# A change to a kernel

A Trainium2 kernel in raw Bass. Each change is traced through the code before it is run; then its result is given, and at the end why.

## The inputs

From the reference program:

~~~python
kernel_name = 'mk_conv_preact_d2_conv_nhwc256_r4_dc814e'
~~~

The reference program's inputs, by name, type and shape:

~~~text
x: float32 [32, 32, 32, 64]
L0_conv_q: float32 [2, 16]
L0_conv_Wk: float32 [64, 32]
L0_conv_Wv: float32 [64, 32]
L0_conv_Wmlp: float32 [32, 4]
L0_conv_alpha: float32 []
L0_conv_We: float32 [4, 3, 3, 64, 64]
L0_conv_be: float32 [4, 64]
L1_conv_t_in_w: float32 [256, 64]
L1_conv_t_conv_w: float32 [128, 4]
L1_conv_t_conv_b: float32 [128]
L1_conv_t_xproj_w: float32 [36, 128]
L1_conv_t_dt_w: float32 [128, 4]
L1_conv_t_dt_b: float32 [128]
L1_conv_t_A_log: float32 [128, 16]
L1_conv_t_D: float32 [128]
L1_conv_t_out_w: float32 [64, 128]
L1_conv_d_in_w: float32 [256, 64]
L1_conv_d_conv_w: float32 [128, 4]
L1_conv_d_conv_b: float32 [128]
L1_conv_d_xproj_w: float32 [36, 128]
L1_conv_d_dt_w: float32 [128, 4]
L1_conv_d_dt_b: float32 [128]
L1_conv_d_A_log: float32 [128, 16]
L1_conv_d_D: float32 [128]
L1_conv_d_out_w: float32 [64, 128]
~~~

## The kernel

This version passes the check below. Parts that the changes do not touch are left out, as marked.

~~~python
from contextlib import ExitStack
import concourse.bass as bass
from concourse import mybir
IMAGES, SIDE, CH = 32, 32, 64
HEADS, DIM_HEAD, EXPERTS, STEPS = 2, 16, 4, 3
PIX = SIDE * SIDE // 2
ROWS2 = SIDE // 2
INNER, STATES, TAPS = 128, 16, 4
SEQS = PIX // SIDE
UNITS = IMAGES * 4
MAIN, ANTI = 3 * 128, 3 * 64
PHASES = 2 * STEPS
def build(nc, x_in, wk, q, wvT, wmlp, alpha, we, be, mamba_w, out, mid_x, mid_n):
    f32, bf16 = mybir.dt.float32, mybir.dt.bfloat16
    ACT, ALU = mybir.ActivationFunctionType, mybir.AluOpType
    X = mybir.AxisListType.X
    ctx = ExitStack()
    def sb(name, shape, dt=f32):
        return ctx.enter_context(nc.sbuf_tensor(name, shape, dt))
    def sem(name):
        return ctx.enter_context(nc.semaphore(name))
    with ctx:
        ident = sb("ident", [128, 128])
# ... lines 24 to 27 left out
        select = sb("select", [128, 2 * STATES, 128], bf16)
# ... lines 29 to 48 left out
        wd = [sb(f"wd{m}", [128, 1]) for m in range(2)]
        wo = [sb(f"wo{m}", [128, CH]) for m in range(2)]
# ... lines 51 to 66 left out
        with ExitStack() as setup_ctx:
            p_setup = [setup_ctx.enter_context(nc.psum_tensor(f"p_setup{i}", [128, 512], f32)) for i in range(4)]
            block = setup_ctx.enter_context(nc.Block())
            @block.sync
            def _(sp):
                for dst, src in loads:
                    sp.dma_start(dst, src).then_inc(weights_loaded, 16)
                sp.wait_ge(weights_loaded, 16 * len(loads))
            @block.gpsimd
            def _(pool):
                def place(ap, fill, base, pattern, count):
                    nc.gpsimd.affine_select(out=ap, in_=ap, compare_op=ALU.not_equal, fill=fill, base=base,
                                            pattern=pattern, channel_multiplier=1).then_inc(const_built, 1)
                    pool.wait_ge(const_built, count)
                pool.wait_ge(const_memset, 5)
                place(ident[:], 1.0, 0, [[-1, 128]], 1)
                place(neg_swap[:, 0:64], -1.0, -64, [[-1, 64]], 2)
                place(neg_swap[:, 64:128], -1.0, 0, [[-1, 64]], 3)
                n = 3
                for off in (0, 1, 64, 65):
                    n += 1
                    place(group_mean[:].rearrange("p (a g k) -> p a g k", a=2, k=2), 0.25, -off,
                          [[0, 2], [-2, 32], [0, 2]], n)
                for off in (0, 64, 96):
                    n += 1
                    place(select[:], 1.0, -off, [[-1, 2 * STATES], [0, 128]], n)
            @block.vector
            def _(dve):
                nc.vector.memset(ident[:], 0.0).then_inc(const_memset, 1)
                nc.vector.memset(neg_swap[:], 0.0).then_inc(const_memset, 1)
                nc.vector.memset(group_mean[:], 0.0).then_inc(const_memset, 1)
                nc.vector.memset(select[:], 0.0).then_inc(const_memset, 1)
                nc.vector.memset(ones[:], 1.0).then_inc(const_memset, 1)
                nc.vector.memset(same_par[:], 0.0).then_inc(dve_chain, 1)
                nc.vector.memset(tie[:], 0.0).then_inc(dve_chain, 1)
                dve.wait_ge(dve_chain, 2)
                nc.vector.memset(same_par[0:64, 0:64], 1.0)
                nc.vector.memset(same_par[64:128, 64:128], 1.0).then_inc(dve_chain, 1)
                for e in range(1, EXPERTS):
                    nc.vector.memset(tie[:, e, 0:e], 1.0).then_inc(dve_chain, 1)
                dve.wait_ge(weights_loaded, 16 * len(loads))
                nc.vector.tensor_tensor(wk_sb[:], wk_sb[:], q_sb[:], ALU.mult).then_inc(dve_chain, 1)
                dve.wait_ge(dve_chain, 7)
                nc.vector.reduce_sum(kq[:], wk_sb[:].rearrange("p (n d) -> p n d", n=HEADS), X).then_inc(dve_chain, 1)
                dve.wait_ge(dve_chain, 8)
                for n in range(HEADS):
                    nc.vector.tensor_scalar(score_w[:, n, :], same_par[:], kq[:, n:n + 1], DIM_HEAD ** -0.5,
                                            ALU.mult, ALU.mult)
                nc.vector.tensor_scalar(gain[:, 2:3], gain[:, 0:1], 0.0, None, ALU.max).then_inc(dve_chain, 1)
                dve.wait_ge(dve_chain, 9)
                dve.wait_ge(gain_act, 3)
                nc.vector.tensor_tensor(gain[:, 3:4], gain[:, 1:2], gain[:, 2:3], ALU.add)
                dve.wait_ge(small_products, 4)
                for n in range(HEADS):
                    nc.vector.tensor_copy(route_w[:, n, :], p_setup[n][:, 0:EXPERTS])
                dve.wait_ge(a_exp, 2)
                for m in range(2):
                    nc.vector.tensor_copy(wdt[m][:], p_setup[2 + m][:, 0:128])
                    nc.vector.tensor_scalar(wa[m][:], wa[m][:], -1.0, None, ALU.mult)
            @block.scalar
            def _(act):
                act.wait_ge(weights_loaded, 16 * len(loads))
                nc.scalar.activation(gain[:, 1:2], gain[:, 0:1], ACT.Abs).then_inc(gain_act, 1)
                act.wait_ge(gain_act, 1)
                nc.scalar.activation(gain[:, 1:2], gain[:, 1:2], ACT.Exp, scale=-1.0).then_inc(gain_act, 1)
                act.wait_ge(gain_act, 2)
                nc.scalar.activation(gain[:, 1:2], gain[:, 1:2], ACT.Ln, bias=1.0).then_inc(gain_act, 1)
                for m in range(2):
                    nc.scalar.activation(wa[m][:], wa[m][:], ACT.Exp).then_inc(a_exp, 1)
            @block.tensor
            def _(pe):
                pe.wait_ge(weights_loaded, 16 * len(loads))
                for n in range(HEADS):
                    nc.tensor.matmul(p_setup[n][:, 0:EXPERTS], wv_sb[:, n, :], wmlp_sb[:, n, :],
                                     start=True, stop=True).then_inc(small_products, 1)
                for m in range(2):
                    nc.tensor.matmul(p_setup[2 + m][:, 0:128], wdt_in[m][:], wdt_out[m][:],
                                     start=True, stop=True).then_inc(small_products, 1)
        stage1(nc, x_in, mid_x, mid_n, dict(
            neg_swap=neg_swap, ones=ones, group_mean=group_mean, tie=tie, score_w=score_w, route_w=route_w,
# ... lines 147 to 149 left out
def stage1(nc, x_in, mid_x, mid_n, c):
    f32 = mybir.dt.float32
    ACT, ALU = mybir.ActivationFunctionType, mybir.AluOpType
    X = mybir.AxisListType.X
    BODIES = IMAGES // 4
    LINKS = 190
    ctx = ExitStack()
    with ctx:
        def sb(name, shape, dt=f32):
            return ctx.enter_context(nc.sbuf_tensor(name, shape, dt))
        def sem(name):
            return ctx.enter_context(nc.semaphore(name))
# ... lines 162 to 183 left out
        parts = sb("parts", [128, 2 * HEADS * EXPERTS + 2 * HEADS])
        NP = 2 * HEADS * EXPERTS
# ... lines 186 to 200 left out
        p_score = [ctx.enter_context(nc.psum_tensor(f"p_score{a}", [128, HEADS, 512], f32)) for a in range(2)]
        p_conv = [ctx.enter_context(nc.psum_tensor(f"p_conv{a}", [128, 512], f32)) for a in range(2)]
        p_small = ctx.enter_context(nc.psum_tensor("p_small", [128, 512], f32))
        P_SWAP, P_SUM, P_MEAN, P_VAR = (slice(0, 4), slice(16, 16 + NP + 4), slice(64, 66), slice(80, 82))
# ... lines 205 to 243 left out
        def _(sp):
            fetched, done = (loaded_x, loaded_y), (stored_x, stored_y)
            def fetch(body, g):
                for a in range(2):
                    sp.dma_start(x0[g][a][:], x_in[4 * body + 2 * g + a]).then_inc(fetched[g], 16)
            def store(body, g):
                sp.wait_ge(x_out, 2 * body + g + 1)
                for a in range(2):
                    sp.dma_start(mid_x[4 * body + 2 * g + a], x1[g][a][:]).then_inc(done[g], 16)
                    sp.dma_start(mid_n[4 * body + 2 * g + a], xn[g][a][:]).then_inc(done[g], 16)
            for g in range(2):
                fetch(0, g)
            with sp.Fori(0, BODIES - 1) as i:
                for g in range(2):
                    store(i, g)
                    sp.wait_ge(done[g], 64 * i + 64)
                    fetch(i + 1, g)
            for g in range(2):
                store(BODIES - 1, g)
                sp.wait_ge(done[g], 64 * BODIES)
        @block.tensor
        def _(pe):
            def group_sums(n):
                pe.wait_ge(gn_mean_in, n + 1)
                nc.tensor.matmul(p_small[:, P_MEAN], c["group_mean"][:], moments[:, :, 0],
                                 start=True, stop=True).then_inc(gn_mean, 1)
                pe.wait_ge(gn_var_in, n + 1)
                nc.tensor.matmul(p_small[:, P_VAR], c["group_mean"][:], gn[:, 2, :],
                                 start=True, stop=True).then_inc(gn_var, 1)
            def score(i, k):
                g, t = k % 2, k // 2
                for a in range(2):
# ... lines 276 to 279 left out
                    for n in range(HEADS):
                        mm = nc.tensor.matmul(p_score[a][:, n, :], c["score_w"][:, n, :], xc[g][a][:],
                                              start=True, stop=True)
                    mm.then_inc(score_done, 1)
            def swap(i, k):
                pe.wait_ge(top_ready, i * PHASES + k + 1)
                nc.tensor.matmul(p_small[:, P_SWAP], c["neg_swap"][:], top[:].rearrange("p a n -> p (a n)"),
                                 start=True, stop=True).then_inc(swap_done, 1)
            def total(i, k):
                pe.wait_ge(parts_ready, i * PHASES + k + 1)
                nc.tensor.matmul(p_small[:, P_SUM], c["ones"][:], parts[:],
                                 start=True, stop=True).then_inc(sum_done, 1)
            def conv(i, k, a):
                g = k % 2
                P = i * PHASES + k
# ... lines 295 to 302 left out
                for w, src in ((w_main, padded), (w_anti, shifted)):
                    for dx in range(3):
                        mm = nc.tensor.matmul(p_conv[a][:], w[g][a][:, dx, :], src[g][a][:, :, dx:dx + SIDE],
                                              start=(n == 0), stop=(n == 5))
                        n += 1
                mm.then_inc(conv_done, 1)
            with pe.Fori(0, BODIES) as i:
                group_sums(4 * i)
# ... lines 311 to 326 left out
        def _(act):
            def group_root(n):
                act.wait_ge(gn_v, n + 1)
                nc.scalar.activation(gn[:, 4, :], gn[:, 3, :], ACT.Ln).then_inc(gn_ln, 1)
                act.wait_ge(gn_ln, n + 1)
                nc.scalar.activation(gn[:, 5, :], gn[:, 4, :], ACT.Exp, scale=-0.5).then_inc(gn_rs, 1)
            def step_out(i, k):
                g = k % 2
                for a in range(2):
                    act.wait_ge(conv_done, (i * PHASES + k) * 2 + a + 1)
                    nc.scalar.activation(xc[g][a][:], p_conv[a][:], ACT.Identity,
                                         bias=bias[g][:, a:a + 1]).then_inc(x_step, 1)
            nc.scalar.preload_act_table_set("natural_log_exp_and_others")
            with act.Fori(0, BODIES) as i:
                group_root(4 * i)
                group_root(4 * i + 1)
                for k in range(PHASES):
                    P = i * PHASES + k
                    act.wait_ge(neg_top_ready, P + 1)
                    for a in range(2):
                        for n in range(HEADS):
                            ex = nc.scalar.activation(attn[a][:, n, :], p_score[a][:, n, :], ACT.Exp,
                                                      bias=neg_top[:, a, n:n + 1],
                                                      accum_out=parts[:, NP + 2 * a + n:NP + 2 * a + n + 1])
                        ex.then_inc(exp_done, 1)
                    act.wait_ge(wexp_in, P + 1)
                    nc.scalar.activation(prob[:], logit[:], ACT.Exp, scale=1.0 / 1.5).then_inc(wexp_done, 1)
                    if 1 <= k <= PHASES - 2:
                        step_out(i, k - 1)
                    act.wait_ge(wsel_ready, P + 1)
                    for a in range(2):
                        act.wait_ge(w_ready, 2 * P + a + 1)
                        nc.scalar.mul(mix0[a][:], c["we"][:, 0, :], wsel[:, a, 0:1])
                        nc.scalar.mul(mix1[a][:], c["we"][:, 1, :], wsel[:, a, 1:2]).then_inc(mix01, 1)
                group_root(4 * i + 2)
                group_root(4 * i + 3)
        @block.gpsimd
        def _(pool):
            for g in range(2):
                for a in range(2):
                    nc.gpsimd.memset(w_anti[g][a][:], 0.0).then_inc(zeroed, 1)
                    nc.gpsimd.memset(shifted[g][a][:], 0.0).then_inc(zeroed, 1)
            pool.wait_ge(zeroed, 8)
            nc.gpsimd.memset(pool_scrap[:], 0.0).then_inc(w_ready, 2)
            nc.gpsimd.memset(pool_scrap2[:], 0.0).then_inc(shifted_ready, 2)
            with pool.Fori(0, BODIES) as i:
                for k in range(PHASES):
                    g, P = k % 2, i * PHASES + k
                    for a in range(2):
                        pool.wait_ge(mix_ready, 2 * P + a + 1)
                        nc.gpsimd.tensor_tensor(w_main[g][a][:].rearrange("p d c -> p (d c)"), mix0[a][:, 0:MAIN],
                                                mix1[a][:, 0:MAIN], ALU.add).then_inc(w_main_done, 1)
                        pool.wait_ge(w_main_done, 2 * P + a + 1)
                        for par in range(2):
                            rows, cols = slice(64 * par, 64 * par + 64), slice(64 - 64 * par, 128 - 64 * par)
                            nc.gpsimd.tensor_tensor(
                                w_anti[g][a][rows, :, cols],
                                mix0[a][rows, MAIN:].rearrange("p (d c) -> p d c", d=3),
                                mix1[a][rows, MAIN:].rearrange("p (d c) -> p d c", d=3),
                                ALU.add).then_inc((w_even_done, w_ready)[par], 1)
                            pool.wait_ge((w_even_done, w_ready)[par], 2 * P + a + 1 + 2 * par)
                    for a in range(2):
                        pool.wait_ge(modul_ready, 2 * P + a + 1)
                        m3 = modul[a][:].rearrange("p (j w) -> p j w", j=ROWS2)
                        x3 = xc[g][a][:].rearrange("p (j w) -> p j w", j=ROWS2)
                        nc.gpsimd.tensor_tensor(shifted[g][a][0:64, 0:ROWS2 - 1, 1:SIDE + 1], m3[0:64, 1:, :],
                                                x3[0:64, 1:, :], ALU.mult).then_inc(shifted_even_done, 1)
                        pool.wait_ge(shifted_even_done, 2 * P + a + 1)
                        nc.gpsimd.tensor_tensor(shifted[g][a][64:128, 1:ROWS2, 1:SIDE + 1], m3[64:128, :ROWS2 - 1, :],
                                                x3[64:128, :ROWS2 - 1, :], ALU.mult).then_inc(shifted_ready, 1)
                        if a == 0 or k < PHASES - 1:
                            pool.wait_ge(shifted_ready, 2 * P + a + 3)
        @block.vector
        def _(dve):
# ... lines 401 to 437 left out
            def phase(i, k):
                g, t = k % 2, k // 2
                P = i * PHASES + k
# ... lines 441 to 458 left out
                for a in range(2):
                    pt = nc.vector.tensor_tensor(
                        parts[:, 8 * a:8 * a + 8].rearrange("p (n e) -> p n e", n=HEADS), c["route_w"][:],
                        pooled[:, 2 * a:2 * a + 2].unsqueeze(2).broadcast_to([128, HEADS, EXPERTS]), ALU.mult)
                pt.then_inc(parts_ready, 1)
                dve.wait_ge(sum_done, P + 1)
                chain(nc.vector.reciprocal(r[:], p_small[:, 16 + NP:16 + NP + 4]))
                nc.vector.tensor_scalar(kmap[:], r[:], float(CH * PIX), c["gain"][:, 3:4], ALU.mult, ALU.mult)
                chain(nc.vector.tensor_tensor(
                    logit_n[:].rearrange("p a n e -> p (a n) e"), p_small[:, 16:16 + NP].rearrange("p (m e) -> p m e", e=4),
                    r[:].unsqueeze(2).broadcast_to([128, 4, EXPERTS]), ALU.mult))
                chain(nc.vector.tensor_tensor(logit[:], logit_n[:, :, 0, :], logit_n[:, :, 1, :], ALU.add))
                chain(nc.vector.scalar_tensor_tensor(logit[:], logit[:], float(CH), allowed[g][:], ALU.mult, ALU.mult))
                chain(nc.vector.tensor_tensor(logit[:], logit[:], penalty[g][:], ALU.add))
                chain(nc.vector.reduce_max(col[:, 0, :], logit[:], X))
                def per_image(j):
                    return col[:, j, :].unsqueeze(2).broadcast_to([128, 2, EXPERTS])
# ... lines 476 to 493 left out
                for a in range(2):
# ... lines 495 to 499 left out
                    dve.wait_ge(modul_ready, 2 * P + a + 1)
                    nc.vector.tensor_tensor(padded[g][a][:, :, 1:SIDE + 1],
                                            modul[a][:].rearrange("p (j w) -> p j w", j=ROWS2),
                                            xc[g][a][:].rearrange("p (j w) -> p j w", j=ROWS2),
# ... lines 504 to 533 left out
def stage2(nc, mid_x, mid_n, out, c):
    f32, bf16 = mybir.dt.float32, mybir.dt.bfloat16
    ACT, ALU = mybir.ActivationFunctionType, mybir.AluOpType
    ident, select, wi, wc, wcb, wbc, wdt, wdtb, wa, wd, wo = (
        c[k] for k in ("ident", "select", "wi", "wc", "wcb", "wbc", "wdt", "wdtb", "wa", "wd", "wo"))
    N = STATES
    HALF = SIDE // 2
    ROWS, COLS = 0, 1
    BODIES = IMAGES - 2
    ctx = ExitStack()
    with ctx:
        def sb(name, shape, dt=f32):
            return ctx.enter_context(nc.sbuf_tensor(name, shape, dt))
        def ps(name):
            return ctx.enter_context(nc.psum_tensor(name, [128, 512], f32))
        def sem(name):
            return ctx.enter_context(nc.semaphore(name))
        norm_in = sb("norm_in", [128, PIX])
        resid = sb("resid", [128, PIX])
        rows_out = sb("rows_out", [128, SIDE, ROWS2])
        cols_in = sb("cols_in", [128, SIDE, ROWS2])
        result = sb("result", [128, ROWS2, SIDE])
        two, four = range(2), range(4)
        xi = sb("xi", [128, SEQS, SIDE])
        gate = [sb(f"gate{b}", [128, PIX]) for b in two]
        xconv = [sb(f"xconv{b}", [128, PIX]) for b in two]
        soft = sb("soft", [128, PIX])
        relu = sb("relu", [128, PIX])
        dt = [sb(f"dt{b}", [128, SEQS, SIDE]) for b in two]
        dtx = [sb(f"dtx{b}", [128, PIX]) for b in two]
        parts = [sb(f"bcparts{b}", [128, PIX], bf16) for b in two]
        rest = sb("rest", [128, PIX])
        drive = [sb(f"drive{b}", [128, PIX]) for b in two]
        state = [sb(f"state{b}", [128, PIX]) for b in four]
        c_sb = [sb(f"c_sb{b}", [128, PIX]) for b in four]
        read = [sb(f"read{b}", [128, PIX]) for b in four]
        y_skip = [sb(f"y_skip{b}", [128, PIX]) for b in two]
        gated = [sb(f"gated{b}", [128, PIX]) for b in two]
        p_a, p_b = ps("p_a"), ps("p_b")
        p_B = [ps("p_B0"), ps("p_B1")]
        p_C = ps("p_C")
        p_decay = [ps("p_decay0"), ps("p_decay1")]
        p_y = ps("p_y")
        norm_loaded = sem("norm_loaded")
        resid_loaded = sem("resid_loaded")
        out_stored = sem("out_stored")
        xz_done = sem("xz_done")
        even_in = sem("even_in")
        xi_copied = sem("xi_copied")
        tap0_done = sem("tap0_done")
        taps_done = sem("taps_done")
        gate_ready = sem("gate_ready")
# ... lines 586 to 592 left out
        part_copied = sem("part_copied")
        rest_ready = sem("rest_ready")
        parts_ready = sem("parts_ready")
        b_done = sem("b_done")
        c_done = sem("c_done")
        c_copied = sem("c_copied")
        decay_done = sem("decay_done")
        drive_done = sem("drive_done")
        scan_done = sem("scan_done")
        read_done = sem("read_done")
        y_added = sem("y_added")
        skip_done = sem("skip_done")
        gated_done = sem("gated_done")
        proj_done = sem("proj_done")
        left = sem("left")
        cols_ready = sem("cols_ready")
        decay_zeroed = sem("decay_zeroed")
        def ge(eng, s, value):
            if not isinstance(value, int) or value > 0:
                eng.wait_ge(s, value)
        def each_unit(eng, slot):
            first = [(ROWS, v % 2, v // 2) for v in range(4)]
            last = [(COLS, v % 2, IMAGES - 2 + v // 2) for v in range(4)]
            def around(i):
                return [(ROWS, 1, i + 1), (COLS, 0, i), (COLS, 1, i), (ROWS, 0, i + 2), (ROWS, 1, i + 2),
                        (COLS, 0, i + 1)]
            for v in range(4):
                slot(v, v % 2, first[v - 1] if v else None, first[v], (first + [(COLS, 0, 0)])[v + 1])
            with eng.Fori(0, BODIES) as i:
                units = around(i)
                for v in range(4):
                    slot(4 + 4 * i + v, v % 2, units[v], units[v + 1], units[v + 2])
            for v in range(4):
                slot(UNITS - 4 + v, v % 2, last[v - 1] if v else (ROWS, 1, IMAGES - 1), last[v],
                     last[v + 1] if v < 3 else None)
        block = ctx.enter_context(nc.Block())
        @block.sync
        def _(sp):
            sp.dma_start(norm_in[:], mid_n[0]).then_inc(norm_loaded, 16)
            sp.dma_start(resid[:], mid_x[0]).then_inc(resid_loaded, 16)
            for n in (1, 2):
                sp.wait_ge(xz_done, 2 * n)
                sp.dma_start(norm_in[:], mid_n[n]).then_inc(norm_loaded, 16)
            with sp.Fori(0, BODIES - 1) as i:
                sp.wait_ge(left, 4 * i + 6)
                sp.dma_start(out[i], result[:].rearrange("p j w -> p (j w)")).then_inc(out_stored, 16)
                sp.wait_ge(xz_done, 4 * i + 8)
                sp.dma_start(norm_in[:], mid_n[i + 3]).then_inc(norm_loaded, 16)
                sp.wait_ge(out_stored, 16 * i + 16)
                sp.dma_start(resid[:], mid_x[i + 1]).then_inc(resid_loaded, 16)
            for n in range(BODIES - 1, IMAGES):
                sp.wait_ge(left, 4 * n + 6 if n < IMAGES - 1 else UNITS)
                sp.dma_start(out[n], result[:].rearrange("p j w -> p (j w)")).then_inc(out_stored, 16)
                sp.wait_ge(out_stored, 16 * (n + 1))
                if n < IMAGES - 1:
                    sp.dma_start(resid[:], mid_x[n + 1]).then_inc(resid_loaded, 16)
        @block.tensor
        def _(pe):
            def project_in(u, unit):
                m, half, image = unit
                if m == ROWS:
                    pe.wait_ge(norm_loaded, 16 * image + 16)
                else:
                    pe.wait_ge(cols_ready, image + 1)
                ge(pe, left, u - 1)
                ge(pe, rest_ready, u)
                x_cols, z_cols = slice(0, INNER), slice(INNER, 2 * INNER)
                if m == ROWS:
                    par = slice(CH * half, CH * half + CH)
                    nc.tensor.matmul(p_a[:], wi[0][par, x_cols], norm_in[par, :], start=True, stop=True)
                    ge(pe, relu_done, u)
                    ge(pe, soft_steps, 3 * u - 2)
                    nc.tensor.matmul(p_b[:], wi[0][par, z_cols], norm_in[par, :],
                                     start=True, stop=True).then_inc(xz_done, 1)
                else:
                    ge(pe, relu_done, u)
                    ge(pe, soft_steps, 3 * u - 2)
                    for p in two:
                        par = slice(CH * p, CH * p + CH)
                        rows_in = cols_in[par, HALF * half:HALF * half + HALF, :]
                        if p:
                            pe.wait_ge(even_in, 2 * image + half + 1)
                        nc.tensor.matmul(p_a[:, 256 * p:256 * p + 256], wi[1][par, x_cols], rows_in,
                                         start=True, stop=True)
                        nc.tensor.matmul(p_b[:, 256 * p:256 * p + 256], wi[1][par, z_cols], rows_in,
                                         start=True, stop=True).then_inc((even_in, xz_done)[p], 1)
            def project_dt_bc(u, b, unit):
                m = unit[0]
                pe.wait_ge(gate_ready, u + 1)
                pe.wait_ge(xconv_ready, u + 1)
                nc.tensor.matmul(p_a[:], wbc[m][:].rearrange("p a n -> p (a n)"), xconv[b][:],
                                 start=True, stop=True).then_inc(bc_done, 1)
                nc.tensor.matmul(p_b[:], wdt[m][:], xconv[b][:], start=True, stop=True).then_inc(dtraw_done, 1)
            def spread(u, b, s):
                if s == 0:
                    pe.wait_ge(parts_ready, u + 1)
                ge(pe, drive_done, N * u + s - 1)
                nc.tensor.matmul(p_B[s % 2][:], select[:, s, :], parts[b][:], start=True, stop=True).then_inc(b_done, 1)
                ge(pe, c_copied, N * u + s)
                nc.tensor.matmul(p_C[:], select[:, N + s, :], parts[b][:], start=True, stop=True).then_inc(c_done, 1)
            def add_state(u, s):
                if s == 0:
                    ge(pe, skip_done, u)
                pe.wait_ge(read_done, N * u + s + 1)
                nc.tensor.matmul(p_y[:], ident[:], read[s % 4][:], start=(s == 0), stop=(s == N - 1)).then_inc(y_added, 1)
            def project_out(u, b, unit, following):
                m, half, _ = unit
                pe.wait_ge(gated_done, u + 1)
                if following:
                    pe.wait_ge(rest_ready, u + 2)
                if m == ROWS:
                    mm = nc.tensor.matmul(p_a[CH * half:CH * half + CH, :], wo[0][:], gated[b][:],
                                          start=True, stop=True)
                else:
                    by_parity = gated[b][:].rearrange("p (n r) -> p n r", r=2)
                    for p in two:
                        mm = nc.tensor.matmul(p_a[CH * p:CH * p + CH, 0:256], wo[1][:], by_parity[:, :, p],
                                              start=True, stop=True)
                mm.then_inc(proj_done, 1)
            def slot(u, b, before, unit, after):
                for s in range(N):
                    spread(u, b, s)
                    if s >= 2:
                        add_state(u, s - 2)
                    elif before:
                        add_state(u - 1, N - 2 + s)
                    if s == 3 and before:
                        project_out(u - 1, 1 - b, before, True)
                    if s == 5 and after:
                        project_in(u + 1, after)
                    if s == 10 and after:
                        project_dt_bc(u + 1, 1 - b, after)
            project_in(0, (ROWS, 0, 0))
            project_dt_bc(0, 0, (ROWS, 0, 0))
            each_unit(pe, slot)
            for s in (N - 2, N - 1):
                add_state(UNITS - 1, s)
            project_out(UNITS - 1, 1, (COLS, 1, IMAGES - 1), False)
        @block.scalar
        def _(act):
            def in_order(bank, m):
                if m == ROWS:
                    return bank[:].rearrange("p (q t) -> p q t", t=SIDE)
                return bank[:].rearrange("p (r w j) -> p w j r", r=2, w=HALF)
            def same_shape(ap, m):
                if m == ROWS:
                    return ap.rearrange("p (q t) -> p q t", t=SIDE)
                return ap.rearrange("p (w j r) -> p w j r", w=HALF, r=2)
            def copy_xi(u, m):
                act.wait_ge(xz_done, u + 1)
                nc.scalar.copy(same_shape(xi[:].rearrange("p q t -> p (q t)"), m), in_order(p_a, m)).then_inc(xi_copied, 1)
                act.wait_ge(xi_copied, u + 1)
                nc.scalar.activation(p_a[:], xi[:].rearrange("p q t -> p (q t)"), ACT.Identity,
                                     bias=wcb[m][:], scale=wc[m][:, TAPS - 1:TAPS]).then_inc(tap0_done, 1)
            def silus(u, b, m):
                ge(act, gated_done, u - 1)
                nc.scalar.activation(same_shape(gate[b][:], m), in_order(p_b, m), ACT.Silu).then_inc(gate_ready, 1)
                act.wait_ge(taps_done, 3 * u + 3)
                ge(act, skip_done, u - 1)
                nc.scalar.activation(xconv[b][:], p_a[:], ACT.Silu).then_inc(xconv_ready, 1)
            def exp_ln_tables():
                nc.scalar.preload_act_table_set("natural_log_exp_and_others")
            def first_part(u, b):
                act.wait_ge(bc_done, u + 1)
                ge(act, c_done, N * (u - 1))
                nc.scalar.copy(parts[b][:], p_a[:]).then_inc(part_copied, 1)
            def softplus_steps(u, m):
                act.wait_ge(dtraw_done, u + 1)
                nc.scalar.activation(soft[:], p_b[:], ACT.Abs, bias=wdtb[m][:]).then_inc(soft_steps, 1)
                act.wait_ge(soft_steps, 3 * u + 1)
                nc.scalar.activation(soft[:], soft[:], ACT.Exp, scale=-1.0).then_inc(soft_steps, 1)
                act.wait_ge(soft_steps, 3 * u + 2)
                nc.scalar.activation(soft[:], soft[:], ACT.Ln, bias=1.0).then_inc(soft_steps, 1)
            def second_part(u, b):
                act.wait_ge(rest_ready, u + 1)
                nc.scalar.copy(parts[b][64:128, :], rest[64:128, :]).then_inc(part_copied, 1)
            def leave_rows(u, unit):
                _, half, image = unit
                rows = slice(CH * half, CH * half + CH)
                act.wait_ge(proj_done, u + 1)
                ge(act, cols_ready, image)
                nc.scalar.copy(rows_out[rows, :, :].rearrange("p w j -> p j w"),
                               p_a[rows, :].rearrange("p (j w) -> p j w", w=SIDE)).then_inc(left, 1)
            def decay(u, b, m, s):
                if s == 0:
                    act.wait_ge(dt_ready, u + 1)
                ge(act, scan_done, N * u + s - 1)
                nc.scalar.activation(p_decay[s % 2][:].rearrange("p (q t) -> p q t", t=SIDE)[:, :, 1:],
                                     dt[b][:, :, 1:], ACT.Exp, scale=wa[m][:, s:s + 1]).then_inc(decay_done, 1)
            def copy_c(u, s):
                act.wait_ge(c_done, N * u + s + 1)
                ge(act, read_done, N * u + s - 3)
                nc.scalar.copy(c_sb[s % 4][:], p_C[:]).then_inc(c_copied, 1)
            def slot(u, b, before, unit, after):
                for s in range(N):
                    decay(u, b, unit[0], s)
                    copy_c(u, s)
                    if s == 4 and before and before[0] == ROWS:
                        leave_rows(u - 1, before)
                    if s == 6 and after:
                        copy_xi(u + 1, after[0])
                    if s == 8 and after:
                        silus(u + 1, 1 - b, after[0])
                        exp_ln_tables()
                    if s == 11 and after:
                        first_part(u + 1, 1 - b)
                        softplus_steps(u + 1, after[0])
                    if s == 12 and after:
                        second_part(u + 1, 1 - b)
            act.wait_ge(decay_zeroed, 2)
            copy_xi(0, ROWS)
            silus(0, 0, ROWS)
            exp_ln_tables()
            first_part(0, 0)
            softplus_steps(0, ROWS)
            second_part(0, 0)
            each_unit(act, slot)
        @block.gpsimd
        def _(pool):
            def read_state(u, s):
                pool.wait_ge(c_copied, N * u + s + 1)
                ge(pool, y_added, N * u + s - 3)
                pool.wait_ge(scan_done, N * u + s + 1)
                nc.gpsimd.tensor_tensor(read[s % 4][:], state[s % 4][:], c_sb[s % 4][:], ALU.mult).then_inc(read_done, 1)
            def apply_gate(u, b):
                ge(pool, proj_done, u - 1)
                pool.wait_ge(gate_ready, u + 1)
                pool.wait_ge(skip_done, u + 1)
                nc.gpsimd.tensor_tensor(gated[b][:], y_skip[b][:], gate[b][:], ALU.mult).then_inc(gated_done, 1)
            def slot(u, b, before, unit, after):
                for s in range(N):
                    read_state(u, s)
                    if s == 1 and before:
                        apply_gate(u - 1, 1 - b)
            each_unit(pool, slot)
            apply_gate(UNITS - 1, 1)
        @block.vector
        def _(dve):
            def earlier_taps(u, m):
                acc = p_a[:].rearrange("p (q t) -> p q t", t=SIDE)
                dve.wait_ge(tap0_done, u + 1)
                for k in range(1, TAPS):
                    nc.vector.scalar_tensor_tensor(acc[:, :, k:], xi[:, :, :SIDE - k], wc[m][:, TAPS - 1 - k:TAPS - k],
                                                   acc[:, :, k:], ALU.mult, ALU.add).then_inc(taps_done, 1)
                    if k < TAPS - 1:
                        dve.wait_ge(taps_done, 3 * u + k)
            def relu_and_rest(u, b, m):
                dve.wait_ge(part_copied, 2 * u + 1)
                nc.vector.tensor_tensor(rest[64:128, :], p_a[64:128, :], parts[b][64:128, :],
                                        ALU.subtract).then_inc(rest_ready, 1)
                dve.wait_ge(dtraw_done, u + 1)
                dve.wait_ge(soft_steps, 3 * u + 1)
                nc.vector.tensor_scalar(relu[:], p_b[:], wdtb[m][:], 0.0, ALU.add, ALU.max).then_inc(relu_done, 1)
            def make_dt(u, b):
                dve.wait_ge(soft_steps, 3 * u + 3)
                dve.wait_ge(relu_done, u + 1)
                ge(dve, decay_done, N * (u - 1))
                nc.vector.tensor_tensor(dt[b][:].rearrange("p q t -> p (q t)"), relu[:], soft[:],
                                        ALU.add).then_inc(dt_ready, 1)
            def third_part_and_dtx(u, b):
                dve.wait_ge(part_copied, 2 * u + 2)
                nc.vector.tensor_tensor(parts[b][96:128, :], rest[96:128, :], parts[b][96:128, :],
                                        ALU.subtract).then_inc(parts_ready, 1)
                dve.wait_ge(dt_ready, u + 1)
                ge(dve, drive_done, N * (u - 1))
                nc.vector.tensor_tensor(dtx[b][:], dt[b][:].rearrange("p q t -> p (q t)"), xconv[b][:],
                                        ALU.mult).then_inc(dtx_ready, 1)
            def make_drive(u, b, s):
                if s == 0:
                    dve.wait_ge(dtx_ready, u + 1)
                dve.wait_ge(b_done, N * u + s + 1)
                ge(dve, scan_done, N * u + s - 1)
                nc.vector.tensor_tensor(drive[s % 2][:], dtx[b][:], p_B[s % 2][:], ALU.mult).then_inc(drive_done, 1)
            def scan(u, s):
                dve.wait_ge(decay_done, N * u + s + 1)
                dve.wait_ge(drive_done, N * u + s + 1)
                ge(dve, read_done, N * u + s - 3)
                nc.vector.tensor_tensor_scan(state[s % 4][:], p_decay[s % 2][:], drive[s % 2][:], 0.0,
                                             ALU.mult, ALU.add).then_inc(scan_done, 1)
            def skip(u, b, m):
                dve.wait_ge(y_added, N * u + N)
                ge(dve, gated_done, u - 1)
                nc.vector.scalar_tensor_tensor(y_skip[b][:], xconv[b][:], wd[m][:], p_y[:],
                                               ALU.mult, ALU.add).then_inc(skip_done, 1)
            def leave_cols(u, unit):
                _, half, image = unit
                dve.wait_ge(proj_done, u + 1)
                dve.wait_ge(resid_loaded, 16 * image + 16)
                cols = slice(HALF * half, HALF * half + HALF)
                nc.vector.tensor_tensor(result[:, :, cols].rearrange("p j w -> p w j"),
                                        p_a[:, 0:256].rearrange("p (w j) -> p w j", w=HALF),
                                        resid[:].rearrange("p (j w) -> p w j", w=SIDE)[:, cols, :],
                                        ALU.add).then_inc(left, 1)
            def hold_rows(image, rows_unit, cols_unit):
                dve.wait_ge(left, rows_unit + 1)
                if cols_unit is not None:
                    dve.wait_ge(xz_done, cols_unit + 1)
                nc.vector.tensor_copy(cols_in[:], rows_out[:]).then_inc(cols_ready, 1)
            def slot(u, b, before, unit, after):
                for s in range(N):
                    make_drive(u, b, s)
                    scan(u, s)
                    if s == 1 and before:
                        skip(u - 1, 1 - b, before[0])
                    if s == 1 and unit[:2] == (COLS, 1) and not (isinstance(u, int) and u == UNITS - 1):
                        hold_rows(unit[2] + 1, u - 2, u)
                    if s == 1 and isinstance(u, int) and u == 3:
                        hold_rows(0, 1, None)
                    if s == 4 and before and before[0] == COLS:
                        leave_cols(u - 1, before)
                    if s == 7 and after:
                        earlier_taps(u + 1, after[0])
                    if s == 11 and after:
                        relu_and_rest(u + 1, 1 - b, after[0])
                    if s == 12 and after:
                        make_dt(u + 1, 1 - b)
                    if s == 13 and after:
                        third_part_and_dtx(u + 1, 1 - b)
            for s in two:
                nc.vector.memset(p_decay[s][:], 0.0).then_inc(decay_zeroed, 1)
            earlier_taps(0, ROWS)
            relu_and_rest(0, 0, ROWS)
            make_dt(0, 0)
            third_part_and_dtx(0, 0)
            each_unit(dve, slot)
            skip(UNITS - 1, 1, COLS)
            leave_cols(UNITS - 1, (COLS, 1, IMAGES - 1))
def kernel(**inputs):
    import numpy as np
    import concourse.bacc as bacc
    from concourse import mybir as mb
    from concourse.bass_utils import run_bass_kernel_spmd as run
    f32 = mb.dt.float32
    nc = bacc.Bacc("TRN2", target_bir_lowering=False, num_devices=1)
    arrays = {}
    def give(name, a):
        a = np.ascontiguousarray(a)
        arrays[name] = a
        return nc.dram_tensor(name, a.shape, f32, kind="ExternalInput").ap()
    def both(a):
        return np.concatenate([a, a], axis=0)
# ... lines 934 to 963 left out
    out = nc.dram_tensor("out_0", (32, 128, 512), f32, kind="ExternalOutput").ap()
    mid_x = nc.dram_tensor("mid_x", (32, 128, 512), f32, kind="Internal").ap()
    mid_n = nc.dram_tensor("mid_n", (32, 128, 512), f32, kind="Internal").ap()
# ... lines 967 to 971 left out
~~~

## The check

Each version is built for the chip and then run in the instruction-level simulator with its race detector on. The run must end, and the outputs must be finite and agree with the reference within bounds. A version can fail by a data race, a semaphore race, a deadlock, NaN or inf, wrong values, a read of memory that it has not written, or a refusal by the build. The simulator fills memory that was never written with NaN and refuses most reads of bytes that still belong to an earlier tile.

## Change 1, to the kernel above

~~~diff
--- before.py
+++ after.py
@@ -540,6 +540,11 @@
     HALF = SIDE // 2
     ROWS, COLS = 0, 1
     BODIES = IMAGES - 2
+    LAG = 3
+    AHEAD = 2
+    AT = dict(skip=3, gate=3, project_out=5, leave_rows=6, leave_cols=6, hold_rows=0,
+              project_in=1, copy_xi=2, taps=3, silus=7, project_dt_bc=9, softplus=10, relu_and_rest=11,
+              second_part=12, make_dt=13, dtx=14)
     ctx = ExitStack()
     with ctx:
         def sb(name, shape, dt=f32):
@@ -563,7 +568,8 @@
         dtx = [sb(f"dtx{b}", [128, PIX]) for b in two]
         parts = [sb(f"bcparts{b}", [128, PIX], bf16) for b in two]
         rest = sb("rest", [128, PIX])
-        drive = [sb(f"drive{b}", [128, PIX]) for b in two]
+        drive = [sb(f"drive{b}", [128, PIX]) for b in four]
+        decays = [sb(f"decays{b}", [128, PIX]) for b in four]
         state = [sb(f"state{b}", [128, PIX]) for b in four]
         c_sb = [sb(f"c_sb{b}", [128, PIX]) for b in four]
         read = [sb(f"read{b}", [128, PIX]) for b in four]
@@ -571,9 +577,8 @@
         gated = [sb(f"gated{b}", [128, PIX]) for b in two]
         p_a, p_b = ps("p_a"), ps("p_b")
         p_B = [ps("p_B0"), ps("p_B1")]
-        p_C = ps("p_C")
-        p_decay = [ps("p_decay0"), ps("p_decay1")]
-        p_y = ps("p_y")
+        p_C = [ps("p_C0"), ps("p_C1")]
+        p_y = [ps("p_y0"), ps("p_y1")]
         norm_loaded = sem("norm_loaded")
         resid_loaded = sem("resid_loaded")
         out_stored = sem("out_stored")
@@ -654,7 +659,6 @@
                     pe.wait_ge(norm_loaded, 16 * image + 16)
                 else:
                     pe.wait_ge(cols_ready, image + 1)
-                ge(pe, left, u - 1)
                 ge(pe, rest_ready, u)
                 x_cols, z_cols = slice(0, INNER), slice(INNER, 2 * INNER)
                 if m == ROWS:
@@ -688,46 +692,44 @@
                     pe.wait_ge(parts_ready, u + 1)
                 ge(pe, drive_done, N * u + s - 1)
                 nc.tensor.matmul(p_B[s % 2][:], select[:, s, :], parts[b][:], start=True, stop=True).then_inc(b_done, 1)
-                ge(pe, c_copied, N * u + s)
-                nc.tensor.matmul(p_C[:], select[:, N + s, :], parts[b][:], start=True, stop=True).then_inc(c_done, 1)
-            def add_state(u, s):
+                ge(pe, c_copied, N * u + s - 1)
+                nc.tensor.matmul(p_C[s % 2][:], select[:, N + s, :], parts[b][:], start=True, stop=True).then_inc(c_done, 1)
+            def add_state(u, b, s):
                 if s == 0:
-                    ge(pe, skip_done, u)
+                    ge(pe, left, u - 1)
                 pe.wait_ge(read_done, N * u + s + 1)
-                nc.tensor.matmul(p_y[:], ident[:], read[s % 4][:], start=(s == 0), stop=(s == N - 1)).then_inc(y_added, 1)
-            def project_out(u, b, unit, following):
+                nc.tensor.matmul(p_y[b][:], ident[:], read[s % 4][:], start=(s == 0), stop=(s == N - 1)).then_inc(y_added, 1)
+            def project_out(u, b, unit):
                 m, half, _ = unit
                 pe.wait_ge(gated_done, u + 1)
-                if following:
-                    pe.wait_ge(rest_ready, u + 2)
                 if m == ROWS:
-                    mm = nc.tensor.matmul(p_a[CH * half:CH * half + CH, :], wo[0][:], gated[b][:],
+                    mm = nc.tensor.matmul(p_y[b][CH * half:CH * half + CH, :], wo[0][:], gated[b][:],
                                           start=True, stop=True)
                 else:
                     by_parity = gated[b][:].rearrange("p (n r) -> p n r", r=2)
                     for p in two:
-                        mm = nc.tensor.matmul(p_a[CH * p:CH * p + CH, 0:256], wo[1][:], by_parity[:, :, p],
+                        mm = nc.tensor.matmul(p_y[b][CH * p:CH * p + CH, 0:256], wo[1][:], by_parity[:, :, p],
                                               start=True, stop=True)
                 mm.then_inc(proj_done, 1)
             def slot(u, b, before, unit, after):
                 for s in range(N):
                     spread(u, b, s)
-                    if s >= 2:
-                        add_state(u, s - 2)
+                    if s >= LAG:
+                        add_state(u, b, s - LAG)
                     elif before:
-                        add_state(u - 1, N - 2 + s)
-                    if s == 3 and before:
-                        project_out(u - 1, 1 - b, before, True)
-                    if s == 5 and after:
+                        add_state(u - 1, 1 - b, N - LAG + s)
+                    if s == AT["project_out"] and before:
+                        project_out(u - 1, 1 - b, before)
+                    if s == AT["project_in"] and after:
                         project_in(u + 1, after)
-                    if s == 10 and after:
+                    if s == AT["project_dt_bc"] and after:
                         project_dt_bc(u + 1, 1 - b, after)
             project_in(0, (ROWS, 0, 0))
             project_dt_bc(0, 0, (ROWS, 0, 0))
             each_unit(pe, slot)
-            for s in (N - 2, N - 1):
-                add_state(UNITS - 1, s)
-            project_out(UNITS - 1, 1, (COLS, 1, IMAGES - 1), False)
+            for s in range(N - LAG, N):
+                add_state(UNITS - 1, 1, s)
+            project_out(UNITS - 1, 1, (COLS, 1, IMAGES - 1))
         @block.scalar
         def _(act):
             def in_order(bank, m):
@@ -766,46 +768,51 @@
             def second_part(u, b):
                 act.wait_ge(rest_ready, u + 1)
                 nc.scalar.copy(parts[b][64:128, :], rest[64:128, :]).then_inc(part_copied, 1)
-            def leave_rows(u, unit):
+            def leave_rows(u, b, unit):
                 _, half, image = unit
                 rows = slice(CH * half, CH * half + CH)
                 act.wait_ge(proj_done, u + 1)
                 ge(act, cols_ready, image)
                 nc.scalar.copy(rows_out[rows, :, :].rearrange("p w j -> p j w"),
-                               p_a[rows, :].rearrange("p (j w) -> p j w", w=SIDE)).then_inc(left, 1)
+                               p_y[b][rows, :].rearrange("p (j w) -> p j w", w=SIDE)).then_inc(left, 1)
             def decay(u, b, m, s):
                 if s == 0:
                     act.wait_ge(dt_ready, u + 1)
-                ge(act, scan_done, N * u + s - 1)
-                nc.scalar.activation(p_decay[s % 2][:].rearrange("p (q t) -> p q t", t=SIDE)[:, :, 1:],
+                ge(act, scan_done, N * u + s - 3)
+                nc.scalar.activation(decays[s % 4][:].rearrange("p (q t) -> p q t", t=SIDE)[:, :, 1:],
                                      dt[b][:, :, 1:], ACT.Exp, scale=wa[m][:, s:s + 1]).then_inc(decay_done, 1)
             def copy_c(u, s):
                 act.wait_ge(c_done, N * u + s + 1)
                 ge(act, read_done, N * u + s - 3)
-                nc.scalar.copy(c_sb[s % 4][:], p_C[:]).then_inc(c_copied, 1)
+                nc.scalar.copy(c_sb[s % 4][:], p_C[s % 2][:]).then_inc(c_copied, 1)
             def slot(u, b, before, unit, after):
                 for s in range(N):
-                    decay(u, b, unit[0], s)
+                    if s + AHEAD < N:
+                        decay(u, b, unit[0], s + AHEAD)
+                    elif after:
+                        decay(u + 1, 1 - b, after[0], s + AHEAD - N)
                     copy_c(u, s)
-                    if s == 4 and before and before[0] == ROWS:
-                        leave_rows(u - 1, before)
-                    if s == 6 and after:
+                    if s == AT["leave_rows"] and before and before[0] == ROWS:
+                        leave_rows(u - 1, 1 - b, before)
+                    if s == AT["copy_xi"] and after:
                         copy_xi(u + 1, after[0])
-                    if s == 8 and after:
+                    if s == AT["silus"] and after:
                         silus(u + 1, 1 - b, after[0])
                         exp_ln_tables()
-                    if s == 11 and after:
+                    if s == AT["softplus"] and after:
                         first_part(u + 1, 1 - b)
                         softplus_steps(u + 1, after[0])
-                    if s == 12 and after:
+                    if s == AT["second_part"] and after:
                         second_part(u + 1, 1 - b)
-            act.wait_ge(decay_zeroed, 2)
+            act.wait_ge(decay_zeroed, 4)
             copy_xi(0, ROWS)
             silus(0, 0, ROWS)
             exp_ln_tables()
             first_part(0, 0)
             softplus_steps(0, ROWS)
             second_part(0, 0)
+            for s in range(AHEAD):
+                decay(0, 0, ROWS, s)
             each_unit(act, slot)
         @block.gpsimd
         def _(pool):
@@ -822,7 +829,7 @@
             def slot(u, b, before, unit, after):
                 for s in range(N):
                     read_state(u, s)
-                    if s == 1 and before:
+                    if s == AT["gate"] and before:
                         apply_gate(u - 1, 1 - b)
             each_unit(pool, slot)
             apply_gate(UNITS - 1, 1)
@@ -861,26 +868,26 @@
                 if s == 0:
                     dve.wait_ge(dtx_ready, u + 1)
                 dve.wait_ge(b_done, N * u + s + 1)
-                ge(dve, scan_done, N * u + s - 1)
-                nc.vector.tensor_tensor(drive[s % 2][:], dtx[b][:], p_B[s % 2][:], ALU.mult).then_inc(drive_done, 1)
+                ge(dve, scan_done, N * u + s - 3)
+                nc.vector.tensor_tensor(drive[s % 4][:], dtx[b][:], p_B[s % 2][:], ALU.mult).then_inc(drive_done, 1)
             def scan(u, s):
                 dve.wait_ge(decay_done, N * u + s + 1)
                 dve.wait_ge(drive_done, N * u + s + 1)
                 ge(dve, read_done, N * u + s - 3)
-                nc.vector.tensor_tensor_scan(state[s % 4][:], p_decay[s % 2][:], drive[s % 2][:], 0.0,
+                nc.vector.tensor_tensor_scan(state[s % 4][:], decays[s % 4][:], drive[s % 4][:], 0.0,
                                              ALU.mult, ALU.add).then_inc(scan_done, 1)
             def skip(u, b, m):
                 dve.wait_ge(y_added, N * u + N)
                 ge(dve, gated_done, u - 1)
-                nc.vector.scalar_tensor_tensor(y_skip[b][:], xconv[b][:], wd[m][:], p_y[:],
+                nc.vector.scalar_tensor_tensor(y_skip[b][:], xconv[b][:], wd[m][:], p_y[b][:],
                                                ALU.mult, ALU.add).then_inc(skip_done, 1)
-            def leave_cols(u, unit):
+            def leave_cols(u, b, unit):
                 _, half, image = unit
                 dve.wait_ge(proj_done, u + 1)
                 dve.wait_ge(resid_loaded, 16 * image + 16)
                 cols = slice(HALF * half, HALF * half + HALF)
                 nc.vector.tensor_tensor(result[:, :, cols].rearrange("p j w -> p w j"),
-                                        p_a[:, 0:256].rearrange("p (w j) -> p w j", w=HALF),
+                                        p_y[b][:, 0:256].rearrange("p (w j) -> p w j", w=HALF),
                                         resid[:].rearrange("p (j w) -> p w j", w=SIDE)[:, cols, :],
                                         ALU.add).then_inc(left, 1)
             def hold_rows(image, rows_unit, cols_unit):
@@ -890,33 +897,37 @@
                 nc.vector.tensor_copy(cols_in[:], rows_out[:]).then_inc(cols_ready, 1)
             def slot(u, b, before, unit, after):
                 for s in range(N):
-                    make_drive(u, b, s)
+                    if s + 1 < N:
+                        make_drive(u, b, s + 1)
+                    elif after:
+                        make_drive(u + 1, 1 - b, 0)
                     scan(u, s)
-                    if s == 1 and before:
+                    if s == AT["skip"] and before:
                         skip(u - 1, 1 - b, before[0])
-                    if s == 1 and unit[:2] == (COLS, 1) and not (isinstance(u, int) and u == UNITS - 1):
+                    if s == AT["hold_rows"] and unit[:2] == (COLS, 1) and not (isinstance(u, int) and u == UNITS - 1):
                         hold_rows(unit[2] + 1, u - 2, u)
-                    if s == 1 and isinstance(u, int) and u == 3:
+                    if s == AT["hold_rows"] and isinstance(u, int) and u == 3:
                         hold_rows(0, 1, None)
-                    if s == 4 and before and before[0] == COLS:
-                        leave_cols(u - 1, before)
-                    if s == 7 and after:
+                    if s == AT["leave_cols"] and before and before[0] == COLS:
+                        leave_cols(u - 1, 1 - b, before)
+                    if s == AT["taps"] and after:
                         earlier_taps(u + 1, after[0])
-                    if s == 11 and after:
+                    if s == AT["relu_and_rest"] and after:
                         relu_and_rest(u + 1, 1 - b, after[0])
-                    if s == 12 and after:
+                    if s == AT["make_dt"] and after:
                         make_dt(u + 1, 1 - b)
-                    if s == 13 and after:
+                    if s == AT["dtx"] and after:
                         third_part_and_dtx(u + 1, 1 - b)
-            for s in two:
-                nc.vector.memset(p_decay[s][:], 0.0).then_inc(decay_zeroed, 1)
+            for s in four:
+                nc.vector.memset(decays[s][:], 0.0).then_inc(decay_zeroed, 1)
             earlier_taps(0, ROWS)
             relu_and_rest(0, 0, ROWS)
             make_dt(0, 0)
             third_part_and_dtx(0, 0)
+            make_drive(0, 0, 0)
             each_unit(dve, slot)
             skip(UNITS - 1, 1, COLS)
-            leave_cols(UNITS - 1, (COLS, 1, IMAGES - 1))
+            leave_cols(UNITS - 1, 1, (COLS, 1, IMAGES - 1))
 def kernel(**inputs):
     import numpy as np
     import concourse.bacc as bacc
~~~

### Trace

1. Hunks in order.
- Constants: LAG=3, AHEAD=2, table AT of step numbers.
- SBUF: `drive` goes from 2 to 4 buffers; new `decays`, 4 of [128, 512] f32.
- PSUM: `p_C` and `p_y` become pairs; `p_decay` goes.
- PE: `project_in` loses its `left` wait; `p_C` wait is one looser; `add_state` waits on `left` instead of `skip_done`; `project_out` writes `p_y[b]` and drops the `rest_ready` wait; lag 3.
- ACT: `leave_rows` reads `p_y[b]`; `decay` writes `decays[s % 4]`, two steps ahead; `decay_zeroed` target 4; prologue decays.
- Pool: gate at step 3.
- DVE: `make_drive` one step ahead; scan, skip and `leave_cols` use the new buffers; memset of four `decays`; a prologue drive.

2. Space. PSUM is p_a, p_b, p_B×2, p_C×2, p_y×2, eight 2 KiB banks, all there are; `p_setup` sits in its own context. SBUF grows by 6 × 2 KiB; the printed stage 2 tiles come to 84 KiB (39 of 2 KiB, two 1 KiB parts, with xi and both dt counted as 2 KiB), far under about 208 KiB. Allocations left out in stage 1 are under its own stack. The build has room.

3. Are `decays` columns t=0 written before the scan reads them? `nc.vector.memset(decays[s][:], 0.0)` runs four times, ACT waits `decay_zeroed, 4` before any decay, and scan waits `decay_done`. Decay writes only `[:, :, 1:]`, so the zeros last. Defined bytes throughout.

4. Rings of four. Decay s waits `scan_done, N*u+s-3`, so scan s-4 is complete before its buffer is rewritten: u=0, s=4 waits 1; u=1, s=0 waits 13, meaning scan 12 of unit 0, and 12 % 4 = 0. Drive uses the same count on DVE. 16 is a multiple of 4, so unit boundaries keep the slots aligned. Scan s waits both `decay_done` and `drive_done` at Nu+s+1. Each counter has one ordered producer, so neither ring can be overrun.

5. `p_B` and `p_C`. spread s waits `drive_done, N*u+s-1`, so drive s-2 has read that p_B bank; `c_copied, N*u+s-1` likewise means copy s-2. At s=2 of unit 0 both waits are 1. Parity banks are safe.

6. `p_y[b]`: who last used the bank when `add_state(u, b, 0)` starts? Unit u-2: its sums, skip, project_out, leave. `ge(pe, left, u - 1)` demands units 0..u-2 left. `left` is raised by ACT and DVE: could leave u-1 stand in for u-2? project_out(u-1) comes at slot u step 5, behind add_state(u,0) at step 3 with that wait, so leave u-1 cannot happen earlier. This also keeps `hold_rows` and SP's `left` waits unambiguous. project_out(u-1) overwrites the sum after `gated_done, u`, which follows `skip_done`, so the sum was read. The open group of unit u is in the other bank; the Trainium skill's page "PSUM — Partial Sum Buffer" says a first matmul clears bits only in its own bank, so that group survives.

7. Is p_a safe without `left` in project_in? No leave reads p_a any more. Remaining last readers for unit u are first_part and rest; `rest_ready` ≥ u+1 covers both, since rest waits `part_copied, 2*u+1`. p_b is covered by `relu_done` and `soft_steps`. The two COLS row tiles into one bank, which the same page says must not overlap, still have `even_in` between them. Nothing lost there.

8. Early units of the pipeline, by slot u:
- project_in(u+1) at PE step 1; copy_xi at ACT 2; taps at DVE 3; silus at ACT 7; project_dt_bc at PE 9; softplus at ACT 10; rest at DVE 11; second_part at ACT 12; make_dt at DVE 13; dtx at DVE 14.
- xi is rewritten only after silus(u) waited `taps_done, 3*u+3`. soft is rewritten at ACT 10 of slot u, after decay(u,0) waited `dt_ready, u+1`.
- silus(u+1) waits `gated_done` ≥ u and `skip_done` ≥ u, both made around step 3.
- make_dt(u+1) waits `decay_done, N*u`: all of unit u-1, the former user of that dt. dtx likewise waits `drive_done, N*u`.
Every reuse is behind a wait.

9. Does look-ahead close a cycle? DVE step 15 does make_drive(u+1,0) before scan(u,15). It needs spread(u+1,0); PE reaches it after add_state(u,12), which needs scan 12 but no later scan, and `parts_ready` from DVE 14, drive 14 and copy 14. Copy 14 follows decay(u+1,0), needing dt_ready from DVE 13. Decay(u+1,1) needs scan 13; copy 15 needs read 11. add_state(u,15) falls at slot u+1 step 2, after scan 15. No cycle.

10. skip(u-1) at DVE 3 needs add_state(u-1,15) at PE 2; that needs read(u-1,15), scan(u-1,15). Pool's read_state(u,3) needs the same y_added and scan(u,3), which precedes skip. Gate then follows; PE 5 takes `gated_done`; leaves at 6. Pool read s needs add s-4, at PE step s-1. These resolve forward.

11. hold_rows at step 0 against project_in at step 1. Slot 3: project_in(4) waits cols_ready 1; DVE first does make_drive(3,1), whose spread is earlier in PE step 1, and scan(3,0), then waits left 2, reached in slot 2. Slot 5: left 4, xz_done 6, both from slot 4. Slot 125: project_in(126) waits cols_ready 32; hold needs left 124 (ACT slot 124, step 6) and xz_done 126. leave_rows waits `cols_ready, image` before overwriting rows_out. Each is met.

12. SP: i=0 needs left 6, reached at slot 6, then xz_done 8, norm 3 for unit 10 (slot 9), and resid 1 for leave_cols(8) in slot 9. result is not rewritten until resid_loaded, which follows out_stored. Both stay ahead of need.

13. Ends. Slot 127 has after=None: decay stops at 15 and drive at 15. PE then adds 13..15 to p_y[1] and projects; DVE skips and leaves with b=1; left reaches 128. Prologue decays 0 and 1 and drive 0 match the first slot starting at decay 2 and drive 1. Silu is followed by the exp/ln table load before the next decay, so functions match their set. Counts are exact.

14. Operands: ACT writes f32 SBUF, the scan reads two SBUF f32 tiles from partition 0, Pool touches no PSUM. All legal.

15. No fault was found. The riskiest new access is add_state restarting `p_y[b]` while a leave could still read it; `ge(pe, left, u - 1)` closes it, with program order keeping the shared count honest. The forecast is that the version passes.

Verdict before the run: it passes the check (chance of passing: 90 in 100).

### Result

The version passed the check.

## Why change 1 passed

A near version deadlocked:

~~~text
DeadlockException: Deadlock detected!
simulate(): machine quiescent with 6 timeline(s) still parked — deadlock:
  Core 0: DVE waits for PE, PE waits for DVE.
  The program has branches, so an instruction said to be still to come may never run.
  Core 0: DVE is stuck at I-6623 (EventSemaphore, just before kernel.py:872): b_done (Sem165) is 50 and must be >= 51. PE I-2557 (Matmult, kernel.py:694) would add 1, but comes 6 instructions after I-2549, where PE is stuck; 141 more instructions would add to it.
[cut]
~~~

From that version to this one:

~~~diff
--- before.py
+++ after.py
@@ -543,5 +543,5 @@
     LAG = 3
     AHEAD = 2
-    AT = dict(skip=3, gate=3, project_out=5, leave_rows=6, leave_cols=6, hold_rows=1,
+    AT = dict(skip=3, gate=3, project_out=5, leave_rows=6, leave_cols=6, hold_rows=0,
               project_in=1, copy_xi=2, taps=3, silus=7, project_dt_bc=9, softplus=10, relu_and_rest=11,
               second_part=12, make_dt=13, dtx=14)
~~~

The first tight place is slot 3, where `cols_ready` must reach PE before PE can go on feeding DVE. PE runs `spread(3, 1)`, its add, then `project_in(4)`. Unit 4 is `(COLS, 0, 0)`, so `pe.wait_ge(cols_ready, image + 1)` asks for 1, and `spread(3, 2)` comes only afterwards. DVE now makes drives one step ahead.

With `hold_rows=0`, DVE needs `make_drive(3, 1)` and `scan(3, 0)` before `hold_rows(0, 1, None)`. That drive waits for `b_done` 50, raised by `spread(3, 1)` ahead of PE's wait. The hold also needs `left` 2, raised in slot 2, and then raises `cols_ready` to 1.

With `hold_rows=1`, `make_drive(3, 2)` comes first and waits for 16·3+2+1 = 51. The message has DVE stuck there: "b_done (Sem165) is 50 and must be >= 51". It puts the missing matmul after the instruction where PE is stuck. That PE instruction is likely the `cols_ready` wait; the printed message does not name it. The cycle rule comes from the code's program order, and the message confirms it.

The earlier passing kernel held at step 1 safely: it called `make_drive(u, b, s)` without look-ahead, and `project_in` stood at step 5.

On a chip. No chip run of this version is shown, and a pass in the simulator leaves that open.

The trace in hindsight. Step 11 decided it: "make_drive(3,1), whose spread is earlier in PE step 1" is the exact order that the near version lost.

Step 2 is false in "39 of 2 KiB": the printed tiles give 41, and 41·2 + 2·1 = 84 KiB, so its total stands.

Step 9 is false in making `make_drive(u+1,0)` need "copy 14". The matmul that raises `b_done` stands before `ge(pe, c_copied, N * u + s - 1)`, and the preceding `spread(u, 15)` waits only through copy 13. The conclusion of no cycle holds.

The pass settles, in the simulator, the doubt over look-ahead deadlock. Step 15 ranked the `p_y` restart as riskiest; the near run shows the hold's position was a real one too.

To carry over. When a producer step is moved ahead on one engine and a wait is moved earlier on another, list both engines' orders at that step. Check that the signal being waited for is issued before its own engine needs anything that stands behind that wait.
